# Clean-up of scratch tiles, semaphores and Pool-engine setup instructions in a sandwich attention and mixture-of-experts kernel

A Trainium2 kernel in raw Bass, reviewed for correctness before it was run.

## The reference

~~~python
import numpy as np
import jax
import jax.numpy as jnp
def _softmax(x, axis=-1):
    return jax.nn.softmax(x, axis=axis)
def _gelu(x):
    return jax.nn.gelu(x, approximate=True)
def _silu(x):
    return jax.nn.silu(x)
def _sigmoid(x):
    return jax.nn.sigmoid(x)
def _layernorm(x, axis=-1, eps=1e-05):
    m = jnp.mean(x, axis=axis, keepdims=True)
    v = jnp.var(x, axis=axis, keepdims=True)
    return (x - m) / jnp.sqrt(v + eps)
def _scatter_add(tgt, idx, src, axis=0):
    return tgt.at[idx].add(src)
def _segment_sum(src, seg, n):
    return jax.ops.segment_sum(src, seg, n)
kernel_name = 'mk_sandwich_d1_jaxref_r8_66b27e'
def setup_inputs(seed: int=0):
    np.random.seed(seed)
    _w = jnp.asarray
    def _L0_attn_setup():
        import jax, jax.numpy as jnp
        import numpy as np
        H = 16
        HD = 64
        W = 128
        G = 32
        EPS = 1e-06
        NEG = -1e+30
        key = jax.random.key(seed)
        ks = jax.random.split(key, 7)
        B, S, D = (1, 1024, 128)
        inner = H * HD
        s = 0.02
        return {'x': jax.random.normal(ks[0], (B, S, D), jnp.float32), 'norm_w': jnp.ones((D,), jnp.float32), 'w_q': jax.random.normal(ks[1], (D, inner), jnp.float32) * s, 'w_k': jax.random.normal(ks[2], (D, inner), jnp.float32) * s, 'w_v': jax.random.normal(ks[3], (D, inner), jnp.float32) * s, 'w_out': jax.random.normal(ks[4], (inner, D), jnp.float32) * s, 'scorer_w': jax.random.normal(ks[5], (D, 1), jnp.float32) * s, 'scorer_b': jnp.zeros((1,), jnp.float32)}
    _L0_attn_in = _L0_attn_setup()
    def _L0_ffn_setup():
        import jax, jax.numpy as jnp
        import numpy as np
        NUM_EXPERTS = 8
        CAPACITY = 80
        key = jax.random.key(seed)
        ks = jax.random.split(key, 5)
        D, E, F = (128, NUM_EXPERTS, 512)
        inputs = jax.random.normal(ks[0], (2, 256, D), dtype=jnp.float32)
        gate_w = jax.random.normal(ks[1], (D, E), dtype=jnp.float32) * 0.02
        gate_b = jnp.zeros((E,), dtype=jnp.float32)
        w1 = jax.random.normal(ks[2], (E, D, F), dtype=jnp.float32) * 0.02
        b1 = jnp.zeros((E, F), dtype=jnp.float32)
        w2 = jax.random.normal(ks[3], (E, F, D), dtype=jnp.float32) * 0.02
        b2 = jnp.zeros((E, D), dtype=jnp.float32)
        return {'inputs': inputs, 'gate_w': gate_w, 'gate_b': gate_b, 'w1': w1, 'b1': b1, 'w2': w2, 'b2': b2}
    _L0_ffn_in = _L0_ffn_setup()
    _d = {'L0_attn_x': _L0_attn_in['x'], 'L0_attn_norm_w': _L0_attn_in['norm_w'], 'L0_attn_w_q': _L0_attn_in['w_q'], 'L0_attn_w_k': _L0_attn_in['w_k'], 'L0_attn_w_v': _L0_attn_in['w_v'], 'L0_attn_w_out': _L0_attn_in['w_out'], 'L0_attn_scorer_w': _L0_attn_in['scorer_w'], 'L0_attn_scorer_b': _L0_attn_in['scorer_b'], 'L0_ffn_gate_w': _L0_ffn_in['gate_w'], 'L0_ffn_gate_b': _L0_ffn_in['gate_b'], 'L0_ffn_w1': _L0_ffn_in['w1'], 'L0_ffn_b1': _L0_ffn_in['b1'], 'L0_ffn_w2': _L0_ffn_in['w2'], 'L0_ffn_b2': _L0_ffn_in['b2']}
    _x0 = _d['L0_attn_x']
    _d['L0_attn_x'] = jax.random.normal(jax.random.fold_in(jax.random.key(seed), 1), (1, 2048, 128), dtype=_x0.dtype)
    del _x0
    return _d
def reference(L0_attn_x, L0_attn_norm_w, L0_attn_w_q, L0_attn_w_k, L0_attn_w_v, L0_attn_w_out, L0_attn_scorer_w, L0_attn_scorer_b, L0_ffn_gate_w, L0_ffn_gate_b, L0_ffn_w1, L0_ffn_b1, L0_ffn_w2, L0_ffn_b2):
    def _L0_attn_ref(x, norm_w, w_q, w_k, w_v, w_out, scorer_w, scorer_b):
        import jax, jax.numpy as jnp
        import numpy as np
        H = 16
        HD = 64
        W = 128
        G = 32
        EPS = 1e-06
        NEG = -1e+30
        B, S, D = x.shape
        h = x * jax.lax.rsqrt(jnp.mean(x * x, axis=-1, keepdims=True) + EPS) * norm_w
        def proj(w):
            return jnp.einsum('bsd,de->bse', h, w).reshape(B, S, H, HD).transpose(0, 2, 1, 3)
        q, k, v = (proj(w_q), proj(w_k), proj(w_v))
        scale = HD ** (-0.5)
        nW = S // W
        qw = q.reshape(B, H, nW, W, HD)
        kw = k.reshape(B, H, nW, W, HD)
        vw = v.reshape(B, H, nW, W, HD)
        ll = jnp.einsum('bhnqd,bhnkd->bhnqk', qw, kw) * scale
        cm = jnp.tril(jnp.ones((W, W), bool))
        ll = jnp.where(cm, ll, NEG).reshape(B, H, S, W)
        scores = (jnp.einsum('bsd,do->bso', h, scorer_w) + scorer_b)[..., 0]
        _, idx = jax.lax.top_k(scores, G)
        kg = jnp.take_along_axis(k, idx[:, None, :, None], axis=2)
        vg = jnp.take_along_axis(v, idx[:, None, :, None], axis=2)
        lg = jnp.einsum('bhsd,bhgd->bhsg', q, kg) * scale
        pos = jnp.arange(S)
        gmask = idx[:, None, None, :] <= pos[None, None, :, None]
        lg = jnp.where(gmask, lg, NEG)
        attn = jax.nn.softmax(jnp.concatenate([ll, lg], axis=-1), axis=-1)
        a_loc = attn[..., :W].reshape(B, H, nW, W, W)
        o = jnp.einsum('bhnqk,bhnkd->bhnqd', a_loc, vw).reshape(B, H, S, HD)
        o = o + jnp.einsum('bhsg,bhgd->bhsd', attn[..., W:], vg)
        o = o.transpose(0, 2, 1, 3).reshape(B, S, H * HD)
        return x + jnp.einsum('bse,ed->bsd', o, w_out)
    def _L0_ffn_ref(inputs, gate_w, gate_b, w1, b1, w2, b2):
        import jax, jax.numpy as jnp
        import numpy as np
        NUM_EXPERTS = 8
        CAPACITY = 80
        D = inputs.shape[-1]
        tokens = inputs.reshape(-1, D)
        logits = tokens @ gate_w + gate_b
        probs = jax.nn.softmax(logits, axis=-1)
        expert_idx = jnp.argmax(probs, axis=-1)
        mask1 = jax.nn.one_hot(expert_idx, NUM_EXPERTS, dtype=jnp.float32)
        pos = jnp.sum(jnp.cumsum(mask1, axis=0) * mask1, axis=-1) - 1.0
        pos = pos.astype(jnp.int32)
        keep = (pos < CAPACITY).astype(jnp.float32)
        gate_prob = jnp.sum(probs * mask1, axis=-1)
        pos_oh = jax.nn.one_hot(pos, CAPACITY, dtype=jnp.float32)
        sec_mask = mask1[:, :, None] * pos_oh[:, None, :] * keep[:, None, None]
        combine_weights = sec_mask * gate_prob[:, None, None]
        dispatch = jnp.einsum('nec,nd->ecd', sec_mask, tokens)
        h = jax.nn.gelu(jnp.einsum('ecd,edf->ecf', dispatch, w1) + b1[:, None, :])
        expert_out = jnp.einsum('ecf,efd->ecd', h, w2) + b2[:, None, :]
        out = jnp.einsum('nec,ecd->nd', combine_weights, expert_out)
        return out.reshape(inputs.shape)
    x = L0_attn_x
    x = x + _layernorm(_L0_attn_ref(_layernorm(x, axis=-1), L0_attn_norm_w, L0_attn_w_q, L0_attn_w_k, L0_attn_w_v, L0_attn_w_out, L0_attn_scorer_w, L0_attn_scorer_b), axis=-1)
    x = x + _layernorm(_L0_ffn_ref(_layernorm(x, axis=-1), L0_ffn_gate_w, L0_ffn_gate_b, L0_ffn_w1, L0_ffn_b1, L0_ffn_w2, L0_ffn_b2), axis=-1)
    return x
_drawn_inputs = setup_inputs
def setup_inputs(seed=0):
    import zlib
    import numpy as np
    out = dict(_drawn_inputs(seed))
    spreads = {'L0_attn_norm_w': (1.0, 0.2),
     'L0_ffn_gate_b': (0.0, 0.1),
     'L0_ffn_b1': (0.0, 0.1),
     'L0_ffn_b2': (0.0, 0.1)}
    factors = {'L0_attn_w_q': 3.087, 'L0_attn_w_k': 3.775}
    for name, (base, spread) in spreads.items():
        noise = np.random.default_rng([zlib.crc32(name.encode()), seed]).standard_normal(out[name].shape)
        drawn = base * np.exp(spread * noise) if base else spread * noise
        out[name] = jnp.asarray(drawn.astype(out[name].dtype))
    for name, factor in factors.items():
        out[name] = (out[name] * factor).astype(out[name].dtype)
    return out
~~~

## The kernel before

This version passed the check below.

Parts that the change does not touch are left out, as marked.

~~~python
from contextlib import ExitStack
import concourse.bass as bass
from concourse import mybir
def build(nc, x, norm_w, w_q, w_k, w_v, w_out, scorer_w, scorer_b, gate_w, gate_b, w1, b1, w2, b2, out):
    f32, f16, u32 = mybir.dt.float32, mybir.dt.float16, mybir.dt.uint32
    ALU, ACT, AX = mybir.AluOpType, mybir.ActivationFunctionType, mybir.AxisListType
    RED = bass.bass_isa.ReduceOp
    P = 128
    S, D = x.shape[1], x.shape[2]
    INNER = w_q.shape[1]
    HD = 64
    H = INNER // HD
    NW = S // P
    G = 32
    K1 = P + G
    CH = INNER // P
    GRP = 4
    NG = H // GRP
    E, F = w1.shape[0], w1.shape[2]
    CAP = 80
    SLOTS = E * CAP
    FC = F // P
    NEG = -2e38
    RMS_EPS, LN_EPS = 1e-6, 1e-5
    WS = 16.0
    EXPONENT = 0x7F800000
    ctx = ExitStack()
    with ctx:
        def sb(name, shape, dt=f32):
            return ctx.enter_context(nc.sbuf_tensor(name, shape, dt))
        def sem(name):
            return ctx.enter_context(nc.semaphore(name))
        X = sb("X", [P, NW, D])
        XN = sb("XN", [P, NW, D])
        GF = sb("GF", [P, NW, D])
        GH, GL = sb("GH", [P, NW, D], f16), sb("GL", [P, NW, D], f16)
        GTH, GTL = sb("GTH", [P, NW, K1], f16), sb("GTL", [P, NW, K1], f16)
        WB = sb("WB", [P, 5 * INNER])
        WF = [WB[:, i * INNER:(i + 1) * INNER] for i in range(4)]
        WPH, WPL = sb("WPH", [P, 4 * INNER], f16), sb("WPL", [P, 4 * INNER], f16)
        MH, ML = (t[:, 0:H * P].rearrange("p (h n) -> p h n", n=P) for t in (WPH, WPL))
        WVH, WVL = (t[:, 2 * INNER:3 * INNER] for t in (WPH, WPL))
        WOH, WOL = (t[:, 3 * INNER:4 * INNER] for t in (WPH, WPL))
        nwcol, nwrow, swrow = sb("nwcol", [P, 1]), sb("nwrow", [P, D]), sb("swrow", [P, D])
        sbcol, nwabs = sb("sbcol", [P, 1]), sb("nwabs", [P, 1])
        gw_sb, gb_sb = sb("gw_sb", [P, E]), sb("gb_sb", [P, E])
        w1_sb, w2_sb = sb("w1_sb", [P, E, F]), sb("w2_sb", [P, E, FC, D])
        W1H, W1L = (t[:].rearrange("p (e f) -> p e f", f=F) for t in (WPH, WPL))
        b1r, b1c, b2b = sb("b1r", [E * FC, P]), sb("b1c", [P, E * FC]), sb("b2b", [P, E, D])
        ident = sb("ident", [P, P])
        upper = sb("upper", [P, P], f16)
        ones = sb("ones", [P, P], f16)
        mask = sb("mask", [P, K1])
        iota_g = sb("iota_g", [P, G])
        iota_s = sb("iota_s", [P, SLOTS], f16)
        ntok = sb("ntok", [P, NW])
        rev_e, base_e = sb("rev_e", [P, E]), sb("base_e", [P, E])
        mhalf = sb("mhalf", [P, NW])
        half_of = sb("half_of", [P, 2])
        zero_row = sb("zero_row", [1, D + 2])
        epscol = sb("epscol", [P, 1])
        idle_p, idle_q, idle_v, idle_w = (sb(n, [P, 1]) for n in ("idle_p", "idle_q", "idle_v", "idle_w"))
        st6 = sb("st6", [P, NW, 6])
        mv = sb("mv", [P, NW, 2])
        vtmp, rstd, rms, std = (sb(n, [P, NW]) for n in ("vtmp", "rstd", "rms", "std"))
        wmax, wred, wpow, winv, wsc = (sb(n, [P, 4]) for n in ("wmax", "wred", "wpow", "winv", "wsc"))
        msc, cneg = sb("msc", [P, 1]), sb("cneg", [P, 1])
        gs, vg_eps, nb_g, nb_x = (sb(n, [P, NW]) for n in ("gs", "vg_eps", "nb_g", "nb_x"))
        cy, ch = sb("cy", [P, 1]), sb("ch", [P, 1])
        w1max2 = sb("w1max2", [P, 2])
        w1max, w1red, w1pow, w1sc = (sb(n, [P, 1]) for n in ("w1max", "w1red", "w1pow", "w1sc"))
        scol = sb("scol", [P, NW])
        srow, t16 = sb("srow", [NW, P]), sb("t16", [NW, G])
        tmax = sb("tmax", [P, 8])
        gteq = sb("gteq", [P, NW, 2])
        gteq16 = sb("gteq16", [P, NW, 2], f16)
        tot16, tot, ngt, need = sb("tot16", [P, 1], f16), sb("tot", [P, 1]), sb("ngt", [P, 1]), sb("need", [P, 1])
        keq, kslot, gslot = (sb(n, [P, NW]) for n in ("keq", "kslot", "gslot"))
        OH = sb("OH", [P, NW, G], f16)
        gi_c, ntok16 = sb("gi_c", [P, G]), sb("ntok16", [P, NW], f16)
        GM = sb("GM", [P, NW, G])
        HGH, HGL = sb("HGH", [P, 4, G], f16), sb("HGL", [P, 4, G], f16)
        AH, AL = sb("AH", [P, H, P], f16), sb("AL", [P, H, P], f16)
        WQT, WKT = (t[:].rearrange("p h n -> p (h n)").bitcast(f32) for t in (AH, AL))
        VF = sb("VF", [P, INNER])
        VH, VL = sb("VH", [P, INNER], f16), sb("VL", [P, INNER], f16)
        VGH, VGL = sb("VGH", [P, NG, GRP * HD], f16), sb("VGL", [P, NG, GRP * HD], f16)
        SM, PR = sb("SM", [P, 2, GRP, K1]), sb("PR", [P, 2, GRP, K1])
        SM_flat = SM[:].rearrange("p a h k -> p (a h k)")
        tall = SM_flat[:, 0:NW * G]
        mn, ssum, rinv = (sb(n, [P, 2, GRP]) for n in ("mn", "ssum", "rinv"))
        PG = sb("PG", [P, GRP, G])
        PTH, PTL = sb("PTH", [P, 2, GRP, P], f16), sb("PTL", [P, 2, GRP, P], f16)
        PGH, PGL = sb("PGH", [P, 2, P], f16), sb("PGL", [P, 2, P], f16)
        OS = sb("OS", [P, INNER])
        OTH, OTL = sb("OTH", [P, CH, P], f16), sb("OTL", [P, CH, P], f16)
        R = sb("R", [P, D])
# ... lines 98 to 101 left out
        T, TH, TL = GF, GH, GL
        TT = X[:].rearrange("p w d -> p (w d)")
# ... lines 104 to 107 left out
        gidx = sb("gidx", [P, NW], u32)
        SEC = WB[:].bitcast(f16).rearrange("p (w s) -> p w s", s=SLOTS)
        DTH, DTL = sb("DTH", [P, SLOTS], f16), sb("DTL", [P, SLOTS], f16)
        HA = SM_flat[:, 0:2 * FC * CAP].rearrange("p (a s) -> p a s", a=2)
        HS = sb("HS", [P, E, FC, CAP])
        EO = PR[:].rearrange("p a h k -> p (a h k)")[0:CAP, 0:E * (D + 2)].rearrange("p (e d) -> p e d", d=D + 2)
        st_e = sb("st_e", [CAP, E, 6])
        Y = sb("Y", [P, NW, D + 2])
        OUT = XN
        ps = [ctx.enter_context(nc.psum_tensor(f"ps{i}", [P, 512], f32)) for i in range(8)]
        SB_, PJ = [ps[0], ps[1]], [ps[2], ps[3]]
        PTG, OB, MISC = ps[5], ps[6], ps[7]
        VG_BANKS = (OB, ps[3])
        PT, PTB = ps[4], [ps[4], ps[7]]
        YB = OB[:, GRP * HD:GRP * HD + D]
        MB = [ps[0], ps[1], ps[4], ps[5]]
        def product_at(h):
            return h % 2 * (H // 2) + h // 2
        def product(h):
            i = product_at(h)
            return MB[i // 4][:, (i % 4) * P:(i % 4 + 1) * P]
        BANKS = (0, 2, 1, 3)
        def heads_in(t, i):
            h = [h for h in range(H) if product_at(h) // 4 == i]
            return t[:, h[0]:h[-1] + 1:2, :]
        top_dram = nc.dram_tensor("top_scratch", [NW, G], f32, kind="Internal").ap()
        eo_dram = nc.dram_tensor("expert_scratch", [SLOTS + 1, D + 2], f32, kind="Internal").ap()
        ld_x = [sem(f"ld_x{i}") for i in range(4)]
        gathered = [sem(f"gathered{i}") for i in range(4)]
        ld_w = [sem(f"ld_w{n}") for n in "qkvo"]
        (ld_nw, ld_small, ld_moe, top_out, top_in, zrow_out, eo_out, s_out) = map(
            sem, ("ld_nw", "ld_small", "ld_moe", "top_out", "top_in", "zrow_out", "eo_out", "s_out"))
        (c_pool, c_wmax, c_wred, c_wsc, c_wh, c_wl, c_stat, c_rstd, c_g, c_gh, c_gl, c_gt, c_gth, c_gtl) = map(
            sem, ("c_pool", "c_wmax", "c_wred", "c_wsc", "c_wh", "c_wl", "c_stat", "c_rstd", "c_g", "c_gh", "c_gl",
                  "c_gt", "c_gth", "c_gtl"))
        dve_chain, pool_chain, act_chain = sem("dve_chain"), sem("pool_chain"), sem("act_chain")
        (c_scol, c_srow, c_t16, c_sel, c_cum, c_ngt, c_tot, c_oh, c_hg, c_hgs, c_gir, c_gk, c_wt, c_wts,
         c_mm, c_wn, c_g2, c_nbg, c_nbx, c_xn, c_ws, c_wvoh, c_wvol, c_w1max, c_w1red, c_w1sc, c_vg, c_vgh, c_vgl) = map(
            sem, ("c_scol", "c_srow", "c_t16", "c_sel", "c_cum", "c_ngt", "c_tot", "c_oh", "c_hg", "c_hgs",
                  "c_gir", "c_gk", "c_wt", "c_wts", "c_mm", "c_wn", "c_g2", "c_nbg",
                  "c_nbx", "c_xn", "c_ws", "c_wvoh", "c_wvol", "c_w1max", "c_w1red", "c_w1sc", "c_vg", "c_vgh", "c_vgl"))
        (scores_done, scores_read, exp_done, rinv_ready, unit_done, unit_hi, unit_lo,
         pt_done, pt_hi, pt_lo, ptg_done, ptg_hi, ptg_lo, pv_done, o_ready, y_done, y_read, var_ready, eps_added,
         ln_rstd, ln_step, mask_set, pg_ready, v_head, v_split, ra_ready, x1_ready) = map(
            sem, ("scores_done", "scores_read", "exp_done", "rinv_ready", "unit_done", "unit_hi",
                  "unit_lo", "pt_done", "pt_hi", "pt_lo", "ptg_done", "ptg_hi", "ptg_lo", "pv_done",
                  "o_ready", "y_done", "y_read", "var_ready", "eps_added", "ln_rstd", "ln_step", "mask_set", "pg_ready",
                  "v_head", "v_split", "ra_ready", "x1_ready"))
        (t_ready, tl_ready, th_ready, tt_done, tt_sb, lg_done, m_ready, lm_ready, le_ready, mcum, sec_ready,
         disp_done, dt_hi, dt_lo, h_done, h_act, h_sum, e_done, eo_sb, eo_rows, idx_ready, w1_hi, w1_lo, fin_var, fin_std,
         fin_mul, fin_add) = map(
            sem, ("t_ready", "tl_ready", "th_ready", "tt_done", "tt_sb", "lg_done", "m_ready", "lm_ready",
                  "le_ready", "mcum", "sec_ready", "disp_done", "dt_hi", "dt_lo", "h_done", "h_act", "h_sum", "e_done",
                  "eo_sb", "eo_rows", "idx_ready", "w1_hi", "w1_lo", "fin_var", "fin_std", "fin_mul", "fin_add"))
        x_v = x[0].rearrange("(w p) d -> p w d", p=P)
        out_v = out[0].rearrange("(w p) d -> p w d", p=P)
        XL = 4
        LO, HI = slice(0, NW // 2), slice(NW // 2, NW)
        FIRST = ["a0", "a1", "a2", "a3", "v0"]
        STEP = [["a0", "v1"], ["oT1", "a1"], ["a2", "v0"], ["a3", "oT0"]]
        def units(w, j):
            if not isinstance(w, int):
                return STEP[j]
            if w == NW:
                return ["oT1"] if j == 0 else []
            none = ["oT1"] if w == 0 else FIRST if w == NW - 1 else []
            return [u for u in STEP[j] if u not in none]
        order = [(-1, u) for u in FIRST] + [(w, u) for w in range(NW + 1) for j in range(NG) for u in units(w, j)]
        order_lo = [x for x in order if x[1][0] != "v"]
        def place(seq, name, w):
            if isinstance(w, int):
                return seq.index((w, name))
            per = seq.index((2, name)) - seq.index((1, name))
            assert all(seq.index((i, name)) == seq.index((1, name)) + per * (i - 1) for i in range(1, NW - 1))
            return w * per + (seq.index((1, name)) - per)
        def unit_no(name, w):
            return place(order, name, w)
        def unit_bank(name, w):
            return PJ[order.index((w if isinstance(w, int) else 2, name)) % 2]
        def wait_split(eng, name, w):
            if name[0] == "v":
                eng.wait_ge(unit_hi, place(order, name, w) + 1)
            else:
                eng.wait_ge(unit_lo, place(order_lo, name, w) + 1)
        def wait_bank(eng, name, w):
            static = isinstance(w, int)
            w2, name2 = order[order.index((w if static else 2, name)) - 2]
            wait_split(eng, name2, w2 if static else w if w2 == 2 else w - 1)
        def later(w, j, k):
# ... lines 197 to 200 left out
        with nc.Block() as block:
            @block.sync
            def _(sp):
                for i in range(NW // XL):
                    sp.dma_start(X[:, i * XL:(i + 1) * XL, :], x_v[:, i * XL:(i + 1) * XL, :]).then_inc(ld_x[i], 16)
                for i, w in enumerate((w_q, w_k, w_v)):
                    sp.dma_start(WF[i], w).then_inc(ld_w[i], 16)
                sp.dma_start(WF[3].rearrange("p (c d) -> p c d", d=D),
                             w_out.rearrange("(c p) d -> p c d", p=P)).then_inc(ld_w[3], 16)
                sp.dma_start(w1_sb[:], w1.rearrange("e d f -> d e f")).then_inc(ld_moe, 16)
                sp.dma_start(w2_sb[:], w2.rearrange("e (c p) d -> p e c d", p=P)).then_inc(ld_moe, 16)
                sp.wait_ge(c_t16, 1)
                sp.dma_start(top_dram, t16[:]).then_inc(top_out, 16)
                sp.wait_ge(top_out, 16)
                sp.dma_start(tall[:], top_dram.rearrange("(a w) g -> a (w g)", a=1).partition_broadcast(P)
                             .rearrange("p a n -> p (a n)")).then_inc(top_in, 16)
                for i in range(2):
                    sp.wait_ge(eo_rows, (i + 1) * E // 2)
                    e0, e1 = i * E // 2, (i + 1) * E // 2
                    sp.dma_start(eo_dram[e0 * CAP:e1 * CAP, :].rearrange("(e s) d -> s e d", s=CAP),
                                 EO[:, e0:e1, :]).then_inc(eo_out, 16)
                for i in range(NW // XL):
                    sp.wait_ge(fin_add, i + 1)
                    sp.dma_start(out_v[:, i * XL:(i + 1) * XL, :], OUT[:, i * XL:(i + 1) * XL, :]).then_inc(s_out, 16)
                sp.wait_ge(s_out, 16 * (NW // XL))
            @block.gpsimd
            def _(pool):
                g = nc.gpsimd
                g.memset(mhalf[:], -0.5)
                g.memset(ident[:], 0.0)
                g.memset(upper[:], 1.0)
                g.memset(ones[:], 1.0)
                g.memset(mask[:, 0:P], 0.0)
                g.memset(zero_row[:], 0.0)
                g.memset(epscol[:], LN_EPS)
                g.memset(VGH[:], 0.0)
                g.memset(VGL[:], 0.0)
                g.memset(half_of[:], 1.0)
                g.iota(iota_g[:], pattern=[[1, G]], base=1, channel_multiplier=0, allow_small_or_imprecise_dtypes=True)
                g.iota(iota_s[:], pattern=[[1, SLOTS]], base=0, channel_multiplier=0,
                       allow_small_or_imprecise_dtypes=True)
                g.iota(ntok[:], pattern=[[P, NW]], base=0, channel_multiplier=1, allow_small_or_imprecise_dtypes=True)
                g.iota(rev_e[:], pattern=[[-1, E]], base=E, channel_multiplier=0, allow_small_or_imprecise_dtypes=True)
                g.iota(base_e[:], pattern=[[CAP, E]], base=0, channel_multiplier=0,
                       allow_small_or_imprecise_dtypes=True).then_inc(pool_chain, 1)
                pool.wait_ge(pool_chain, 1)
                g.affine_select(out=ident[:], in_=ident[:], compare_op=ALU.not_equal, fill=1.0, base=0,
                                pattern=[[-1, P]], channel_multiplier=1)
                g.affine_select(out=upper[:], in_=upper[:], compare_op=ALU.is_ge, fill=0.0, base=0,
                                pattern=[[1, P]], channel_multiplier=-1)
                g.affine_select(out=mask[:, 0:P], in_=mask[:, 0:P], compare_op=ALU.is_ge, fill=NEG, base=0,
                                pattern=[[-1, P]], channel_multiplier=1)
                g.affine_select(out=half_of[:, 0:1], in_=half_of[:, 0:1], compare_op=ALU.is_ge, fill=0.0, base=HD - 1,
                                pattern=[[0, 1]], channel_multiplier=-1)
                g.affine_select(out=half_of[:, 1:2], in_=half_of[:, 1:2], compare_op=ALU.is_ge, fill=0.0, base=-HD,
                                pattern=[[0, 1]], channel_multiplier=1).then_inc(c_pool, 1)
                g.dma_start(eo_dram[SLOTS:SLOTS + 1, :], zero_row[:]).then_inc(zrow_out, 16)
                for i, (src, dst, c) in enumerate(((vg_eps, gs, HI), (vg_eps, gs, LO), (vtmp, rstd, slice(0, NW)))):
                    pool.wait_ge(c_stat, 1)
                    g.tensor_tensor(dst[:, c], src[:, c], mhalf[:, c], ALU.pow).then_inc(c_rstd, 1)
                    if i == 1:
                        pool.wait_ge(c_wmax, 1)
                        g.partition_all_reduce(wred[:], wmax[:], P, RED.max).then_inc(c_wred, 1)
                pool.wait_ge(c_gh, 1)
                g.tensor_tensor(GL[:], GF[:], GH[:], ALU.subtract).then_inc(c_gl, 1)
                for i, hi, lo in ((2, WVH, WVL), (3, WOH, WOL)):
                    pool.wait_ge(c_wvoh, i - 1)
                    g.tensor_tensor(lo, WF[i], hi, ALU.subtract).then_inc(c_wvol, 1)
                def ln_pow(n, var, vt, r):
                    pool.wait_ge(var_ready, n)
                    g.tensor_tensor(vt[:], var[:, 1:2], epscol[:], ALU.add).then_inc(eps_added, 1)
                    pool.wait_ge(eps_added, n)
                    g.tensor_tensor(r[:], vt[:], mhalf[:, 0:1], ALU.pow).then_inc(ln_rstd, 1)
                def split_v(half, unit, readers, splits_before):
                    v_s = slice(half * 512, (half + 1) * 512)
                    pool.wait_ge(unit_hi, unit + 1)
                    if readers is not None:
                        pool.wait_ge(pv_done, readers)
                        pool.wait_ge(v_split, splits_before)
                    g.tensor_tensor(idle_q[:], mhalf[:, 0:1], mhalf[:, 0:1], ALU.add)
                    g.tensor_scalar(VH[:, v_s], VF[:, v_s], 1.0, None, ALU.mult).then_inc(v_head, 1)
                    pool.wait_ge(v_head, splits_before + 1)
                    g.tensor_tensor(VL[:, v_s], VF[:, v_s], VH[:, v_s], ALU.subtract).then_inc(v_split, 1)
                def body(w, first=False, last=False):
                    split_v(1, unit_no("v1", w), None if first else w * 4, w * 2 + 1)
                    if not first:
                        ln_pow(w * 2 - 1, m1, v1, r1)
                        add_x(w)
                        ln_pow(w * 2, m2, v2, r2)
                    if not last:
                        split_v(0, unit_no("v0", w), w * 4 + 2, w * 2 + 2)
                def add_x(w):
# ... lines 293 to 309 left out
                for i in range(4):
                    rest_of_t(i)
                pool.wait_ge(idx_ready, 1)
                pool.wait_ge(eo_out, 32)
                pool.wait_ge(zrow_out, 16)
                for w in range(NW):
                    g.indirect_dma_start(out=Y[:, w, :], out_offset=None, in_=eo_dram,
                                         in_offset=bass.IndirectOffsetOnAxis(ap=gidx[:, w:w + 1], axis=0)
                                         ).then_inc(gathered[w // XL], 16)
            @block.scalar
            def _(act):
# ... lines 321 to 342 left out
                for i in range(4):
                    act.wait_ge(c_wt, i + 1)
                    a_.activation((WQT, WKT)[i // 2][:, (i % 2) * 512:(i % 2 + 1) * 512], MB[i][:], ACT.Copy).then_inc(c_wts, 1)
                for i in range(4):
                    if i == 2:
# ... lines 348 to 417 left out
                for half in range(2):
                    for i in range(GRP):
                        src = VG_BANKS[half]
                        last = a_.activation(
                            VGH[i * G:(i + 1) * G, half * 2:half * 2 + 2, i * HD:(i + 1) * HD],
                            src[i * G:(i + 1) * G, :].rearrange("p (j i d) -> p j i d", j=2, i=GRP)[:, :, i, :], ACT.Copy)
                last.then_inc(c_vgh, 1)
# ... lines 425 to 449 left out
                for i in range(4):
                    a_.activation(W1H[:, 2 * i:2 * i + 2, :], w1_sb[:, 2 * i:2 * i + 2, :], ACT.Copy,
                                  scale=w1sc[:]).then_inc(w1_hi, 1)
                act.wait_ge(disp_done, 1)
                a_.activation(DTH[:, 0:512], ps[0][:], ACT.Copy).then_inc(dt_hi, 1)
                a_.activation(DTH[:, 512:SLOTS], ps[1][:, 0:SLOTS - 512], ACT.Copy).then_inc(dt_hi, 1)
                for e in range(E):
                    act.wait_ge(h_sum, e + 1)
                    a_.activation(HS[:, e].rearrange("p c s -> p (c s)"), HA[:, e % 2, :], ACT.Gelu_apprx_tanh
                                  ).then_inc(h_act, 1)
                for i in range(NW // XL):
                    c = slice(i * XL, (i + 1) * XL)
                    act.wait_ge(fin_var, i + 1)
                    a_.activation(std[:, c], vtmp[:, c], ACT.Sqrt).then_inc(fin_std, 1)
            @block.vector
            def _(dve):
                v = nc.vector
                chain = [0]
                def link(ins):
                    chain[0] += 1
                    ins.then_inc(dve_chain, 1)
                    dve.wait_ge(dve_chain, chain[0])
                for i in range(NW // XL):
                    dve.wait_ge(ld_x[i], 16)
# ... lines 474 to 512 left out
                link(last)
                v.tensor_scalar(scol[:], scol[:], sbcol[:], None, ALU.add).then_inc(c_scol, 1)
                rests_of_gt(2)
                rests_of_gt(3)
# ... lines 517 to 524 left out
                link(v.tensor_tensor(cy[:], wpow[:, 2:3], wpow[:, 3:4], ALU.mult))
                v.tensor_scalar(cneg[:], cneg[:], -(HD ** -0.5), None, ALU.mult)
                v.tensor_scalar(cy[:], cy[:], 1 / WS ** 2, None, ALU.mult).then_inc(c_wsc, 1)
                dve.wait_ge(c_srow, 1)
                link(v.tensor_copy(srow[:], MISC[0:NW, 0:P]))
                for r in range(G // 8):
                    link(v.max(t16[:, 8 * r:8 * r + 8], srow[:]))
                    if r < G // 8 - 1:
                        link(v.match_replace(srow[:], t16[:, 8 * r:8 * r + 8], srow[:], -3e38))
                dve.sem_inc(c_t16, 1)
                def rest_of(unit, dst, hi, bank):
                    dve.wait_ge(unit_hi, unit + 1)
# ... lines 537 to 554 left out
                link(v.tensor_scalar(gteq[:, :, 1], scol[:], tmax[:, 7:8], None, ALU.is_equal))
                dve.wait_ge(c_pool, 1)
                v.tensor_reduce(tot[:], gteq[:, :, 0], AX.X, ALU.add)
                link(v.tensor_copy(gteq16[:], gteq[:]))
                v.tensor_copy(tot16[:], tot[:]).then_inc(c_sel, 1)
                rest_of(3, *parts(FIRST[3]), PJ[1])
                dve.wait_ge(c_cum, 1)
                cum = MISC[:, 128:128 + 2 * NW].rearrange("p (w e) -> p w e", e=2)
                link(v.tensor_copy(ngt[:], MISC[:, 192:193]))
# ... lines 564 to 571 left out
                link(v.tensor_tensor(OH[:], gslot[:].unsqueeze(2).broadcast_to([P, NW, G]),
                                     iota_g[:].unsqueeze(1).broadcast_to([P, NW, G]), ALU.is_equal))
                dve.sem_inc(c_oh, 1)
                dve.wait_ge(c_gir, 1)
                link(v.tensor_copy(gi_c[:], MISC[:, 256:256 + G]))
                link(v.tensor_tensor(GM[:], gi_c[:].unsqueeze(1).broadcast_to([P, NW, G]),
                                     ntok[:].unsqueeze(2).broadcast_to([P, NW, G]), ALU.is_gt))
                link(v.tensor_scalar(GM[:], GM[:], NEG, None, ALU.mult))
                dve.wait_ge(c_hg, 1)
                v.tensor_copy(HGH[:], PT[:, 0:G].unsqueeze(1).broadcast_to([P, 4, G]))
                v.tensor_copy(HGL[:], PT[:, G:2 * G].unsqueeze(1).broadcast_to([P, 4, G])).then_inc(c_hgs, 1)
                dve.wait_ge(c_hgs, 1)
                for src, dst in ((HGH, GTH), (HGL, GTL)):
                    last = v.tensor_copy(dst[:, :, P:K1], src[:, 0:1, :].broadcast_to([P, NW, G]))
                last.then_inc(c_gk, 1)
                dve.wait_ge(c_xn, 1)
                v.tensor_copy(b1c[:], MISC[:, 448:448 + E * FC]).then_inc(y_read, 1)
                def maxima(w, j):
# ... lines 590 to 595 left out
                    if not at_start(w, j):
                        dve.wait_ge(exp_done, w * 4 + (j - 1))
                    v.memset(idle_v[:], 0.0)
                    p = j % 2
                    for i in range(GRP):
# ... lines 601 to 610 left out
                def take_o(w, j):
# ... lines 612 to 616 left out
                    if j == 2 and not (isinstance(w, int) and w == 0):
                        dve.wait_ge(unit_done, unit_no("oT1", w) + 1)
                    v.tensor_tensor(OS[:, j * GRP * HD:(j + 1) * GRP * HD].rearrange("p (h d) -> p h d", d=HD),
                                    OB[:, 0:GRP * HD].rearrange("p (h d) -> p h d", d=HD),
                                    rinv[:, p, :].unsqueeze(2).broadcast_to([P, GRP, HD]), ALU.mult).then_inc(o_ready, 1)
                def take_r(w):
                    dve.wait_ge(y_done, w)
# ... lines 624 to 627 left out
                    dve.wait_ge(ln_step, w * 2 - 1)
                    v.memset(idle_w[:], 0.0)
                    v.bn_aggr(m1[:], s1[:]).then_inc(var_ready, 1)
                def take_ra(w):
# ... lines 632 to 634 left out
                def take_x1(w):
                    dve.wait_ge(x1_ready, w)
                    v.bn_stats(s2[:], X1[:, w - 1, :]).then_inc(ln_step, 1)
                    dve.wait_ge(ln_step, w * 2)
                    v.memset(idle_w[:], 0.0)
                    v.bn_aggr(m2[:], s2[:]).then_inc(var_ready, 1)
                def take_t(w):
# ... lines 642 to 677 left out
                for half in range(2):
                    for i in range(GRP):
                        src = VG_BANKS[half]
                        dst = (slice(i * G, (i + 1) * G), slice(half * 2, half * 2 + 2), slice(i * HD, (i + 1) * HD))
                        last = v.tensor_tensor(
                            VGL[dst], src[i * G:(i + 1) * G, :].rearrange("p (j i d) -> p j i d", j=2, i=GRP)[:, :, i, :],
# ... lines 684 to 730 left out
                for w in range(NW):
                    v.tensor_scalar(SEC[:, w, :], iota_s[:], slotv[:, w:w + 1], None, ALU.is_equal).then_inc(sec_ready, 1)
                link(v.tensor_scalar(gix[:], kept[:], -float(SLOTS + 1), float(SLOTS + 1), ALU.mult, ALU.add))
                link(v.tensor_tensor(gix[:], gix[:], slotv[:], ALU.add))
                v.tensor_copy(gidx[:], gix[:]).then_inc(idx_ready, 1)
                for i in range(4):
                    dve.wait_ge(w1_hi, i + 1)
                    e = slice(2 * i, 2 * i + 2)
                    v.scalar_tensor_tensor(W1L[:, e].rearrange("p e f -> p (e f)"), w1_sb[:, e].rearrange("p e f -> p (e f)"),
                                           w1sc[:], W1H[:, e].rearrange("p e f -> p (e f)"), ALU.mult, ALU.subtract
                                           ).then_inc(w1_lo, 1)
                dve.wait_ge(dt_hi, 1)
                v.tensor_tensor(DTL[:, 0:512], ps[0][:], DTH[:, 0:512], ALU.subtract).then_inc(dt_lo, 1)
                dve.wait_ge(dt_hi, 2)
                v.tensor_tensor(DTL[:, 512:SLOTS], ps[1][:, 0:SLOTS - 512], DTH[:, 512:SLOTS], ALU.subtract).then_inc(dt_lo, 1)
                def bias_out(e):
                    dve.wait_ge(e_done, e + 1)
                    link(v.tensor_tensor(EO[:, e, 0:D], ps[6 + e % 2][0:CAP, 0:D], b2b[0:CAP, e, :], ALU.add))
                    dve.sem_inc(eo_sb, 1)
                    link(v.bn_stats(st_e[:, e, :], EO[:, e, 0:D]))
                    v.bn_aggr(EO[:, e, D:D + 2], st_e[:, e, :]).then_inc(eo_rows, 1)
                for e in range(E):
                    dve.wait_ge(h_done, e + 1)
# ... lines 754 to 763 left out
                for i in range(NW // XL):
                    c = slice(i * XL, (i + 1) * XL)
                    dve.wait_ge(gathered[i], 16 * XL)
                    link(v.tensor_tensor(vtmp[:, c], Y[:, c, D + 1], gp2[:, c], ALU.mult))
                    v.tensor_scalar(vtmp[:, c], vtmp[:, c], LN_EPS, None, ALU.add).then_inc(fin_var, 1)
                    dve.wait_ge(fin_std, i + 1)
                    link(v.reciprocal(rstd[:, c], std[:, c]))
                    link(v.tensor_tensor(rms[:, c], rstd[:, c], rstd[:, c], ALU.mult))
# ... lines 772 to 778 left out
                    link(last)
                    v.tensor_tensor(OUT[:, c, :], OUT[:, c, :], X1[:, c, :], ALU.add).then_inc(fin_add, 1)
            @block.tensor
            def _(pe):
# ... lines 783 to 787 left out
                def running_count(dst, src, n):
# ... lines 789 to 791 left out
                    return last
                pe.wait_ge(c_pool, 1)
                for i in range(4):
                    if i % 2 == 0:
                        pe.wait_ge(c_wn, i // 2 + 1)
                    for k in range(4):
                        c = (i % 2) * 4 + k
                        last = tr(MB[i][:, k * P:(k + 1) * P], WF[i // 2][:, c * P:(c + 1) * P], ident[:])
                    last.then_inc(c_wt, 1)
                def turn_g(i):
                    if i >= 2:
# ... lines 803 to 806 left out
                def products(heads):
                    for h in heads:
                        rows, cols = slice((h % 2) * HD, (h % 2 + 1) * HD), slice(h // 2 * P, (h // 2 + 1) * P)
                        last = mm(product(h), WQT[rows, cols], WKT[rows, cols], start=True, stop=True)
                        if h % 8 >= 6:
# ... lines 812 to 814 left out
                turn_g(1)
                pe.wait_ge(c_wts, 4)
                products(range(H // 2))
                pe.wait_ge(c_g2, 1)
                turn_g(2)
                turn_g(3)
                pe.wait_ge(c_scol, 1)
                tr(MISC[0:NW, 0:P], scol[:], ident[:]).then_inc(c_srow, 1)
                products(range(H // 2, H))
                def weight_unit(name, w, bank):
# ... lines 825 to 836 left out
                for i, name in enumerate(FIRST):
# ... lines 838 to 841 left out
                    weight_unit(name, 0, PJ[i % 2])
                pe.wait_ge(c_sel, 1)
                running_count(MISC[:, 128:128 + 2 * NW], gteq16[:].rearrange("p w e -> p (w e)"), 2)
                mm(MISC[:, 192:193], ones[:], tot16[:], start=True, stop=True).then_inc(c_cum, 1)
                pe.wait_ge(c_oh, 1)
                for w in range(NW):
                    last = mm(MISC[:, 256:256 + G], ntok16[:, w:w + 1].broadcast_to([P, P]), OH[:, w, :],
                              start=(w == 0), stop=(w == NW - 1))
                pe.wait_ge(ld_small, 16 * 7)
                tr(MISC[:, 448:448 + E * FC], b1r[:], ident[0:E * FC, 0:E * FC]).then_inc(c_gir, 1)
                pe.wait_ge(c_gl, 1)
                for part, src in ((0, GH), (G, GL)):
                    for w in range(NW):
                        last = mm(PT[:, part:part + G], src[:, w, :], OH[:, w, :], start=(w == 0), stop=(w == NW - 1))
                last.then_inc(c_hg, 1)
                pe.wait_ge(c_hgs, 1)
                pe.wait_ge(c_gk, 1)
                def global_values():
                    hgh, hgl = (t[:].rearrange("p a g -> p (a g)") for t in (HGH, HGL))
# ... lines 861 to 888 left out
                def values(w, j):
# ... lines 890 to 897 left out
                    p = j % 2
                    three(OB[:, 0:GRP * HD], PGH[:, p], PGL[:, p], VGH[:, j, :], VGL[:, j, :], True, False)
                    for i in range(GRP):
                        f = slice((GRP * j + i) * HD, (GRP * j + i + 1) * HD)
                        last = three(OB[:, i * HD:(i + 1) * HD], PTH[:, p, i, :], PTL[:, p, i, :], VH[:, f], VL[:, f],
                                     False, i == GRP - 1)
                    last.then_inc(pv_done, 1)
# ... lines 905 to 978 left out
                for w in range(NW):
                    pe.wait_ge(sec_ready, w + 1)
                    pe.wait_ge(tl_ready, w // 4 + 1)
                    for src in (TH, TL):
                        a, b = (w == 0 and src is TH), (w == NW - 1 and src is TL)
                        mm(ps[0][:], src[:, w, :], SEC[:, w, 0:512], start=a, stop=b)
                        last = mm(ps[1][:, 0:SLOTS - 512], src[:, w, :], SEC[:, w, 512:SLOTS], start=a, stop=b)
                last.then_inc(disp_done, 1)
                def down(e):
                    pe.wait_ge(h_act, e + 1)
                    if e >= 2:
                        pe.wait_ge(eo_sb, e - 1)
                    for c in range(FC):
                        last = mm(ps[6 + e % 2][0:CAP, 0:D], HS[:, e, c, :], w2_sb[:, e, c, :], start=(c == 0), stop=(c == FC - 1))
                    last.then_inc(e_done, 1)
                for e in range(E):
                    pe.wait_ge(w1_lo, e // 2 + 1)
                    if e >= 4:
                        pe.wait_ge(h_sum, e - 3)
# ... lines 998 to 1008 left out
_INS = ['L0_attn_x', 'L0_attn_norm_w', 'L0_attn_w_q', 'L0_attn_w_k', 'L0_attn_w_v', 'L0_attn_w_out',
        'L0_attn_scorer_w', 'L0_attn_scorer_b', 'L0_ffn_gate_w', 'L0_ffn_gate_b', 'L0_ffn_w1', 'L0_ffn_b1',
        'L0_ffn_w2', 'L0_ffn_b2']
def kernel(**inputs):
# ... lines 1013 to 1018 left out
    for name in _INS:
        a = _np.ascontiguousarray(inputs[name])
        arrays[f"in_{name}"] = a
        args.append(nc.dram_tensor(f"in_{name}", a.shape, _mybir.dt.from_np(a.dtype), kind="ExternalInput").ap())
    shape = inputs['L0_attn_x'].shape
    args.append(nc.dram_tensor("out_0", shape, _mybir.dt.float32, kind="ExternalOutput").ap())
# ... lines 1025 to 1028 left out
~~~

## The change

The change removes tiles and semaphores that the kernel no longer needs: `half_of`, `idle_p`, `act_chain`, `c_ngt`, `c_tot` and `fin_mul`. It also shortens the Pool engine's set-up by taking out the instructions that built `half_of` and a small DMA beside them, so that `c_pool` is signalled as soon as `mask` is done. The arithmetic of attention, routing and experts is meant to stay the same, with fewer semaphores and less work at the start.

~~~diff
--- before.py
+++ after.py
@@ -55,12 +55,11 @@
         iota_s = sb("iota_s", [P, SLOTS], f16)
         ntok = sb("ntok", [P, NW])
         rev_e, base_e = sb("rev_e", [P, E]), sb("base_e", [P, E])
         mhalf = sb("mhalf", [P, NW])
-        half_of = sb("half_of", [P, 2])
         zero_row = sb("zero_row", [1, D + 2])
         epscol = sb("epscol", [P, 1])
-        idle_p, idle_q, idle_v, idle_w = (sb(n, [P, 1]) for n in ("idle_p", "idle_q", "idle_v", "idle_w"))
+        idle_q, idle_v, idle_w = (sb(n, [P, 1]) for n in ("idle_q", "idle_v", "idle_w"))
         st6 = sb("st6", [P, NW, 6])
         mv = sb("mv", [P, NW, 2])
         vtmp, rstd, rms, std = (sb(n, [P, NW]) for n in ("vtmp", "rstd", "rms", "std"))
         wmax, wred, wpow, winv, wsc = (sb(n, [P, 4]) for n in ("wmax", "wred", "wpow", "winv", "wsc"))
@@ -139,12 +138,12 @@
             sem, ("ld_nw", "ld_small", "ld_moe", "top_out", "top_in", "zrow_out", "eo_out", "s_out"))
         (c_pool, c_wmax, c_wred, c_wsc, c_wh, c_wl, c_stat, c_rstd, c_g, c_gh, c_gl, c_gt, c_gth, c_gtl) = map(
             sem, ("c_pool", "c_wmax", "c_wred", "c_wsc", "c_wh", "c_wl", "c_stat", "c_rstd", "c_g", "c_gh", "c_gl",
                   "c_gt", "c_gth", "c_gtl"))
-        dve_chain, pool_chain, act_chain = sem("dve_chain"), sem("pool_chain"), sem("act_chain")
-        (c_scol, c_srow, c_t16, c_sel, c_cum, c_ngt, c_tot, c_oh, c_hg, c_hgs, c_gir, c_gk, c_wt, c_wts,
+        dve_chain, pool_chain = sem("dve_chain"), sem("pool_chain")
+        (c_scol, c_srow, c_t16, c_sel, c_cum, c_oh, c_hg, c_hgs, c_gir, c_gk, c_wt, c_wts,
          c_mm, c_wn, c_g2, c_nbg, c_nbx, c_xn, c_ws, c_wvoh, c_wvol, c_w1max, c_w1red, c_w1sc, c_vg, c_vgh, c_vgl) = map(
-            sem, ("c_scol", "c_srow", "c_t16", "c_sel", "c_cum", "c_ngt", "c_tot", "c_oh", "c_hg", "c_hgs",
+            sem, ("c_scol", "c_srow", "c_t16", "c_sel", "c_cum", "c_oh", "c_hg", "c_hgs",
                   "c_gir", "c_gk", "c_wt", "c_wts", "c_mm", "c_wn", "c_g2", "c_nbg",
                   "c_nbx", "c_xn", "c_ws", "c_wvoh", "c_wvol", "c_w1max", "c_w1red", "c_w1sc", "c_vg", "c_vgh", "c_vgl"))
         (scores_done, scores_read, exp_done, rinv_ready, unit_done, unit_hi, unit_lo,
          pt_done, pt_hi, pt_lo, ptg_done, ptg_hi, ptg_lo, pv_done, o_ready, y_done, y_read, var_ready, eps_added,
@@ -154,12 +153,12 @@
                   "o_ready", "y_done", "y_read", "var_ready", "eps_added", "ln_rstd", "ln_step", "mask_set", "pg_ready",
                   "v_head", "v_split", "ra_ready", "x1_ready"))
         (t_ready, tl_ready, th_ready, tt_done, tt_sb, lg_done, m_ready, lm_ready, le_ready, mcum, sec_ready,
          disp_done, dt_hi, dt_lo, h_done, h_act, h_sum, e_done, eo_sb, eo_rows, idx_ready, w1_hi, w1_lo, fin_var, fin_std,
-         fin_mul, fin_add) = map(
+         fin_add) = map(
             sem, ("t_ready", "tl_ready", "th_ready", "tt_done", "tt_sb", "lg_done", "m_ready", "lm_ready",
                   "le_ready", "mcum", "sec_ready", "disp_done", "dt_hi", "dt_lo", "h_done", "h_act", "h_sum", "e_done",
-                  "eo_sb", "eo_rows", "idx_ready", "w1_hi", "w1_lo", "fin_var", "fin_std", "fin_mul", "fin_add"))
+                  "eo_sb", "eo_rows", "idx_ready", "w1_hi", "w1_lo", "fin_var", "fin_std", "fin_add"))
         x_v = x[0].rearrange("(w p) d -> p w d", p=P)
         out_v = out[0].rearrange("(w p) d -> p w d", p=P)
         XL = 4
         LO, HI = slice(0, NW // 2), slice(NW // 2, NW)
@@ -234,9 +233,8 @@
                 g.memset(zero_row[:], 0.0)
                 g.memset(epscol[:], LN_EPS)
                 g.memset(VGH[:], 0.0)
                 g.memset(VGL[:], 0.0)
-                g.memset(half_of[:], 1.0)
                 g.iota(iota_g[:], pattern=[[1, G]], base=1, channel_multiplier=0, allow_small_or_imprecise_dtypes=True)
                 g.iota(iota_s[:], pattern=[[1, SLOTS]], base=0, channel_multiplier=0,
                        allow_small_or_imprecise_dtypes=True)
                 g.iota(ntok[:], pattern=[[P, NW]], base=0, channel_multiplier=1, allow_small_or_imprecise_dtypes=True)
@@ -248,14 +246,9 @@
                                 pattern=[[-1, P]], channel_multiplier=1)
                 g.affine_select(out=upper[:], in_=upper[:], compare_op=ALU.is_ge, fill=0.0, base=0,
                                 pattern=[[1, P]], channel_multiplier=-1)
                 g.affine_select(out=mask[:, 0:P], in_=mask[:, 0:P], compare_op=ALU.is_ge, fill=NEG, base=0,
-                                pattern=[[-1, P]], channel_multiplier=1)
-                g.affine_select(out=half_of[:, 0:1], in_=half_of[:, 0:1], compare_op=ALU.is_ge, fill=0.0, base=HD - 1,
-                                pattern=[[0, 1]], channel_multiplier=-1)
-                g.affine_select(out=half_of[:, 1:2], in_=half_of[:, 1:2], compare_op=ALU.is_ge, fill=0.0, base=-HD,
-                                pattern=[[0, 1]], channel_multiplier=1).then_inc(c_pool, 1)
-                g.dma_start(eo_dram[SLOTS:SLOTS + 1, :], zero_row[:]).then_inc(zrow_out, 16)
+                                pattern=[[-1, P]], channel_multiplier=1).then_inc(c_pool, 1)
                 for i, (src, dst, c) in enumerate(((vg_eps, gs, HI), (vg_eps, gs, LO), (vtmp, rstd, slice(0, NW)))):
                     pool.wait_ge(c_stat, 1)
                     g.tensor_tensor(dst[:, c], src[:, c], mhalf[:, c], ALU.pow).then_inc(c_rstd, 1)
                     if i == 1:
~~~

## The check

The check is the build for the chip, then a run in the instruction-level simulator with its race detector on. The run must end, and the outputs must be finite and agree with the reference within bounds. The ways it can end:

A. it passes
B. a data race: two accesses to the same memory (SBUF, PSUM or DRAM) that nothing orders, a PSUM bank conflict among them
C. a semaphore race: a wait that different increments can meet, or an increment or clear that is not ordered with a wait and can change what the wait sees
D. deadlock or hang: instructions wait on each other for ever, whether the build finds the cycle, the simulator stops, or the run times out
E. NaN or inf turns up in an output or on the way
F. wrong values: finite, but they differ from the reference by more than the check allows
G. a read of memory that was never written or still holds another tile's data, or an access out of bounds
H. the build refuses the kernel: no space, an operand or instruction that the hardware rules do not allow, or a check of the builder such as low-precision accumulation
I. the chip stops the program with an error

## The review, before the run

**`zrow_out` and the spare expert row (least trust).** The earlier version issued `g.dma_start(eo_dram[SLOTS:SLOTS + 1, :], zero_row[:]).then_inc(zrow_out, 16)` right after the `half_of` selects. The diff deletes that line and adds no replacement.

Three related things remain:
- the memset `g.memset(zero_row[:], 0.0)`;
- the semaphore in the `ld_nw ... zrow_out, eo_out, s_out` tuple;
- in the Pool tail, after `pool.wait_ge(eo_out, 32)`, the line `pool.wait_ge(zrow_out, 16)`.

No other visible line increments `zrow_out`. The SP stores of `EO` increment `eo_out`, the gathers increment `gathered[...]`, and the output stores increment `s_out`. The wait asked for 16, exactly one DMA's completion (the Trainium skill's "DMA: Bandwidth & Descriptors": a finished DMA adds 16). After the change the count is 0 against a wait of 16.

**Consequences by engine.**
- Pool passes `idx_ready` at 1 and `eo_out` at 2 × 16 = 32, then stops at `zrow_out`. None of the NW = 16 indirect gathers is issued.
- DVE stops in the final loop at `dve.wait_ge(gathered[0], 16 * XL)`, which needs 64 and sees 0. `fin_var` is therefore never raised.
- ScalarE stops at `act.wait_ge(fin_var, 1)`.
- SP stops at `sp.wait_ge(fin_add, 1)`, so no output block is stored and `s_out` never reaches 64.
- TensorE has nothing that depends on the gathers and can finish.

This is a single unmet wait with everything downstream behind it, and the run cannot end.

**If the wait were absent too.** The row is needed. `gix` is `-(SLOTS+1)*kept + (SLOTS+1) + slotv`. For dropped tokens that should select spare row 640, taking `slotv` as -1 there. With 2048 tokens and 8 × 80 = 640 slots, at least 1408 tokens are dropped. They would read a DRAM row that nothing writes, giving NaN or an unwritten read. The wait on Pool comes first, so that is never reached.

**`c_pool`.** The increment moves from the last `half_of` select to the `mask` select. It still fires once, and the `ident` and `upper` selects still precede it on Pool. Consumers wait for 1 (`pe.wait_ge(c_pool, 1)`, `dve.wait_ge(c_pool, 1)`). The old form also relied on the last select to cover the earlier ones. Safe.

**`pool_chain`.** The increment stays on the `base_e` iota and the wait stays at 1. The removed memset of `half_of` was not its carrier. Safe.

**`c_stat`, `c_rstd`, `c_wmax`.** The Pool loop over `vg_eps` and `vtmp` is unchanged. Pool only reaches it sooner, and each step still waits on a semaphore. Safe.

**Removed names.** `half_of`, `idle_p`, `act_chain`, `c_ngt`, `c_tot` and `fin_mul` have no use in the visible lines beyond their declarations and the deleted instructions. Pool uses `idle_q`; DVE uses `idle_v` and `idle_w`. The tuple unpackings still match: `c_ngt` and `c_tot` leave both the names and the strings, and so does `fin_mul`. The three idle names match their three strings. A use in an omitted line would fail the build with a name error, which is a small risk.

**Space and layout.** SBUF use falls by 12 bytes per partition of tile data. Every remaining tile keeps its shape and dtype. PSUM banks, matmul flags and numerics are untouched.

**Races.** The deleted DMA was the only visible writer of row `SLOTS`. The `EO` stores cover rows 0 to 639 only. Removing it creates no new unordered pair, because the gathers never start.

Chances: A 2%, B 1%, C 1%, D 91%, E 1%, F 0.5%, G 2%, H 1%, I 0.5%.

Forecast: D

## The result

The version deadlocked.

~~~text
DeadlockException: Deadlock detected!
simulate(): machine quiescent with 21 timeline(s) still parked — deadlock:
  core 0 I-1804: parked on SemWait { wait: SyncWait { sync_type: semaphore, id: 104, ant_name: Some("gathered0"), wait_mode: sem_ge_imm, wait_value: Some(64), wait_reg: None }, receive_overhead_ns: 7 }
  core 0 I-1806: parked on DeviceAcquire { device: Engine { engine: DVE, component: WAIT_STAGE }, role: OTHER, parts: DeviceParts { mask: 65535, mode: 0 } }
  core 0 I-1808: parked on DeviceAcquire { device: Engine { engine: DVE, component: WAIT_STAGE }, role: OTHER, parts: DeviceParts { mask: 65535, mode: 0 } }
  core 0 I-1810: parked on DeviceAcquire { device: Engine { engine: DVE, component: WAIT_STAGE }, role: OTHER, parts: DeviceParts { mask: 65535, mode: 0 } }
  core 0 I-1812: parked on DeviceAcquire { device: Engine { engine: DVE, component: WAIT_STAGE }, role: OTHER, parts: DeviceParts { mask: 65535, mode: 0 } }
  core 0 I-1813: parked on DeviceAcquire { device: Engine { engine: DVE, component: WAIT_STAGE }, role: OTHER, parts: DeviceParts { mask: 65535, mode: 0 } }
  core 0 I-1815: parked on DeviceAcquire { device: Engine { engine: DVE, component: WAIT_STAGE }, role: OTHER, parts: DeviceParts { mask: 65535, mode: 0 } }
  core 0 I-1817: parked on DeviceAcquire { device: Engine { engine: DVE, component: WAIT_STAGE }, role: OTHER, parts: DeviceParts { mask: 65535, mode: 0 } }
  core 0 I-1819: parked on DeviceAcquire { device: Engine { engine: DVE, component: WAIT_STAGE }, role: OTHER, parts: DeviceParts { mask: 65535, mode: 0 } }
  core 0 I-1824: parked on DeviceAcquire { device: Engine { engine: DVE, component: ISSUE_QUEUE }, role: OTHER, parts: DeviceParts { mask: 65535, mode: 0 } }
  core 0 I-290: parked on SemWait { wait: SyncWait { sync_type: semaphore, id: 117, ant_name: Some("zrow_out"), wait_mode: sem_ge_imm, wait_value: Some(16), wait_reg: None }, receive_overhead_ns: 8 }
  core 0 I-3547: parked on DeviceAcquire { device: Engine { engine: Activation, component: WAIT_STAGE }, role: OTHER, parts: DeviceParts { mask: 65535, mode: 0 } }
  core 0 I-3553: parked on SemWait { wait: SyncWait { sync_type: semaphore, id: 97, ant_name: Some("barrier_Pool_Activation_PE_DVE_SP_release"), wait_mode: sem_ge_imm, wait_value: Some(1), wait_reg: None }, receive_overhead_ns: 12 }
  core 0 I-71: parked on SemWait { wait: SyncWait { sync_type: semaphore, id: 215, ant_name: Some("fin_add"), wait_mode: sem_ge_imm, wait_value: Some(1), wait_reg: None }, receive_overhead_ns: 0 }
  core
~~~

## The repair

A later version passed the same check. Against the failing version:

~~~diff
--- before.py
+++ after.py
@@ -147,20 +147,20 @@
                   "c_nbx", "c_xn", "c_ws", "c_wvoh", "c_wvol", "c_w1max", "c_w1red", "c_w1sc", "c_vg", "c_vgh", "c_vgl"))
         (scores_done, scores_read, exp_done, rinv_ready, unit_done, unit_hi, unit_lo,
          pt_done, pt_hi, pt_lo, ptg_done, ptg_hi, ptg_lo, pv_done, o_ready, y_done, y_read, var_ready, eps_added,
          ln_rstd, ln_step, mask_set, pg_ready, v_head, v_split, ra_ready, x1_ready) = map(
             sem, ("scores_done", "scores_read", "exp_done", "rinv_ready", "unit_done", "unit_hi",
                   "unit_lo", "pt_done", "pt_hi", "pt_lo", "ptg_done", "ptg_hi", "ptg_lo", "pv_done",
                   "o_ready", "y_done", "y_read", "var_ready", "eps_added", "ln_rstd", "ln_step", "mask_set", "pg_ready",
                   "v_head", "v_split", "ra_ready", "x1_ready"))
         (t_ready, tl_ready, th_ready, tt_done, tt_sb, lg_done, m_ready, lm_ready, le_ready, mcum, sec_ready,
-         disp_done, dt_hi, dt_lo, h_done, h_act, h_sum, e_done, eo_sb, eo_rows, idx_ready, w1_hi, w1_lo, fin_var, fin_std,
-         fin_add) = map(
+         disp_done, dt_hi, dt_lo, h_done, h_act, h_sum, e_done, eo_sb, eo_rows, idx_ready, w1_hi, w1_lo, fin_var,
+         fin_std, fin_add) = map(
             sem, ("t_ready", "tl_ready", "th_ready", "tt_done", "tt_sb", "lg_done", "m_ready", "lm_ready",
                   "le_ready", "mcum", "sec_ready", "disp_done", "dt_hi", "dt_lo", "h_done", "h_act", "h_sum", "e_done",
                   "eo_sb", "eo_rows", "idx_ready", "w1_hi", "w1_lo", "fin_var", "fin_std", "fin_add"))
         x_v = x[0].rearrange("(w p) d -> p w d", p=P)
         out_v = out[0].rearrange("(w p) d -> p w d", p=P)
         XL = 4
         LO, HI = slice(0, NW // 2), slice(NW // 2, NW)
         FIRST = ["a0", "a1", "a2", "a3", "v0"]
         STEP = [["a0", "v1"], ["oT1", "a1"], ["a2", "v0"], ["a3", "oT0"]]
@@ -242,18 +242,19 @@
                 g.iota(base_e[:], pattern=[[CAP, E]], base=0, channel_multiplier=0,
                        allow_small_or_imprecise_dtypes=True).then_inc(pool_chain, 1)
                 pool.wait_ge(pool_chain, 1)
                 g.affine_select(out=ident[:], in_=ident[:], compare_op=ALU.not_equal, fill=1.0, base=0,
                                 pattern=[[-1, P]], channel_multiplier=1)
                 g.affine_select(out=upper[:], in_=upper[:], compare_op=ALU.is_ge, fill=0.0, base=0,
                                 pattern=[[1, P]], channel_multiplier=-1)
                 g.affine_select(out=mask[:, 0:P], in_=mask[:, 0:P], compare_op=ALU.is_ge, fill=NEG, base=0,
                                 pattern=[[-1, P]], channel_multiplier=1).then_inc(c_pool, 1)
+                g.dma_start(eo_dram[SLOTS:SLOTS + 1, :], zero_row[:]).then_inc(zrow_out, 16)
                 for i, (src, dst, c) in enumerate(((vg_eps, gs, HI), (vg_eps, gs, LO), (vtmp, rstd, slice(0, NW)))):
                     pool.wait_ge(c_stat, 1)
                     g.tensor_tensor(dst[:, c], src[:, c], mhalf[:, c], ALU.pow).then_inc(c_rstd, 1)
                     if i == 1:
                         pool.wait_ge(c_wmax, 1)
                         g.partition_all_reduce(wred[:], wmax[:], P, RED.max).then_inc(c_wred, 1)
                 pool.wait_ge(c_gh, 1)
                 g.tensor_tensor(GL[:], GF[:], GH[:], ALU.subtract).then_inc(c_gl, 1)
                 for i, hi, lo in ((2, WVH, WVL), (3, WOH, WOL)):
~~~

## Which parts matter

Each of these was run through the same check:

- only the part of the repair at lines 156 to 157 (from `disp_done, dt_hi, dt_lo, h_done, h_act, h_sum, e_done, eo_sb, eo_rows,`) of the failing version: deadlocked, as before
- only the part of the repair at lines 251 to 251 (from `for i, (src, dst, c) in enumerate(((vg_eps, gs, HI), (vg_eps, gs, LO),`) of the failing version: passed the check

## Why

**The fault.** The change deletes the only visible line that increments `zrow_out`:

`g.dma_start(eo_dram[SLOTS:SLOTS + 1, :], zero_row[:]).then_inc(zrow_out, 16)`

It stood directly after the `half_of` selects and was removed with them. It does not use `half_of`. It copies `zero_row` into the spare row `SLOTS` of `eo_dram`. The memset of `zero_row`, the semaphore and the wait for it all stay.

**Code order on Pool.** Near the end of the Pool block stand, in this order:
- `pool.wait_ge(idx_ready, 1)`
- `pool.wait_ge(eo_out, 32)`
- `pool.wait_ge(zrow_out, 16)`
- the loop of `g.indirect_dma_start(...)` with `.then_inc(gathered[w // XL], 16)`

The count of `zrow_out` stays at 0 and the wait asks for 16. The instruction that should signal is not late or blocked: it no longer exists. The tool shows this directly, as I-290 parked on "zrow_out" with "wait_value: Some(16)".

**How it spreads.** The gathers come after that wait, so none is issued.
- On DVE, `dve.wait_ge(gathered[i], 16 * XL)` precedes every `fin_var` and `fin_add` increment in the last loop. With XL = 4 the first trip needs 64. I-1804 is parked on "gathered0" with value 64, and later DVE instructions queue behind it.
- On SP, `sp.wait_ge(fin_add, i + 1)` precedes the output stores. I-71 is parked on "fin_add" with value 1, the first trip.
- ScalarE also has a parked instruction, I-3547. The code puts `act.wait_ge(fin_var, i + 1)` there, and `fin_var` comes after the DVE wait. The printed message is cut short before any line naming `fin_var`.

This is a chain hanging from one unmet wait, not a cycle of engines waiting for each other.

**The repair.** The line at 251 puts the DMA back after the `c_pool` increment, and `half_of` stays removed. Run alone, that part passed the check. The other part, at 156 to 157, only breaks a line of names differently. Run alone, it still deadlocked, so it has nothing to do with the fault.

**Cure or silence.** Restoring the DMA is a cure. It supplies the missing increment and also writes the row. The `EO` stores cover only expert rows 0 to 639, so no other visible line writes row 640. Dropping `pool.wait_ge(zrow_out, 16)` instead would release Pool but leave that row unwritten (not run). By the visible arithmetic, a token with `kept` = 0 gets index 641 plus its `slotv`. That selects row 640 if `slotv` is -1 there, but the lines that set it are left out. The simulator fills unwritten memory with NaN, so that variant would be expected to fail in another way.

**Not settled.** The message does not say which engine I-3553 belongs to. It waits on a barrier release, which fits an engine that had finished its block. The removal of the unused tiles and semaphores is cleared by the passing run, which keeps it.

## On a chip

Yes: the Pool engine would wait for an increment that no instruction produces, so the run would be expected to time out (not run on a chip). This rests on the kernel's code and on the Trainium skill's "Debugging Trainium Hangs", which lists an unsatisfiable semaphore wait among the usual causes of a kernel hang.

## The review in hindsight

The review named the cause and the right letter. The deciding step was to take the deleted DMA as two things, a data write and an increment, and then search for what remained of `zrow_out`. It found `pool.wait_ge(zrow_out, 16)` and set "the count is 0 against a wait of 16". It then followed the wait forward in code order to `gathered[0]` needing 64 and to `fin_add` needing 1. The tool printed all three of these waits with these values.

Its section on removing the wait as well kept the loss of the row's data apart from the hang, which shows why restoring the DMA is the proper repair. It marked its reading of `slotv` as an assumption. The passing repair also bears out its finding that `c_pool`, `pool_chain` and the removed names are safe. No real flaw appears.

## What to carry to other kernels

When instructions are deleted as unused, list the `then_inc` of each one and search for every wait on that semaphore; a wait for a positive count on a semaphore that nothing increments any more can never be met. Check a deleted DMA twice, once for the semaphore it raises and once for the bytes it writes, because removing the wait as well would leave those bytes unwritten. In a deadlock report, look for the parked wait whose increments no remaining instruction makes; the other parked waits may only follow from it.
